# A change to a kernel

A Trainium2 kernel in raw Bass. Each change is traced through the code before it is run; then its result is given, and at the end why.

## The inputs

From the reference program:

~~~python
kernel_name = 'mk_gnn_resnorm_d4_gnn_r16_0a25a1'
~~~

The reference program's inputs, by name, type and shape:

~~~text
x: float32 [3125, 256]
src: int32 [53125]
dst: int32 [53125]
edge_type_3: int32 [53125]
edge_type_8: int32 [53125]
edge_weight: float32 [53125]
node_type_4: int32 [3125]
L0_gnn_W: float32 [256, 256]
L0_gnn_M: float32 [256, 256]
L1_gnn_W0: float32 [256, 256]
L1_gnn_al0: float32 [4, 64]
L1_gnn_ar0: float32 [4, 64]
L1_gnn_b0: float32 [256]
L1_gnn_W1: float32 [256, 256]
L1_gnn_al1: float32 [4, 64]
L1_gnn_ar1: float32 [4, 64]
L1_gnn_b1: float32 [256]
L2_gnn_W_Q: float32 [3, 4, 8, 32, 32]
L2_gnn_W_K: float32 [3, 4, 8, 32, 32]
L2_gnn_W_V: float32 [3, 4, 8, 32, 32]
L2_gnn_W_E: float32 [3, 3, 8, 32, 32]
L2_gnn_mu: float32 [3, 8, 3]
L2_gnn_Wo: float32 [3, 256, 256]
L2_gnn_bo: float32 [3, 256]
L2_gnn_ln1_g: float32 [3, 256]
L2_gnn_ln1_b: float32 [3, 256]
L2_gnn_ln2_g: float32 [3, 256]
L2_gnn_ln2_b: float32 [3, 256]
L2_gnn_w1: float32 [3, 256, 1024]
L2_gnn_b1: float32 [3, 1024]
L2_gnn_w2: float32 [3, 1024, 256]
L2_gnn_b2: float32 [3, 256]
L2_gnn_out_g: float32 [256]
L2_gnn_out_b: float32 [256]
L3_gnn_weight: float32 [8, 8192]
~~~

## The kernel

This version passes the check below. Parts that the changes do not touch are left out, as marked.

~~~python
from contextlib import ExitStack, contextmanager
import numpy as np
import concourse.bass as bass
from concourse import mybir
F32 = mybir.dt.float32
BF16 = mybir.dt.bfloat16
I32 = mybir.dt.int32
ALU = mybir.AluOpType
ACT = mybir.ActivationFunctionType
AX = mybir.AxisListType
P = 128
N = 3125
D = 256
E = 53125
T = -(-N // P)
# ... lines 16 to 18 left out
EP, EJ = 128, 416
RG, RP = 4, 104
SORT_J = 16
NSORT = EJ // SORT_J
EXTRA = EP * EJ - E
LASTCOL = EP - EXTRA
PAIRS = (E + 255 * T) // 256
# ... lines 26 to 43 left out
class Link:
    def __init__(self, eng, sem, idle=None):
        self.idle = idle
        self.eng, self.sem, self.base, self.n, self.i, self.per = eng, sem, 0, 0, None, 0
    def do(self, ins):
        ins.then_inc(self.sem, 1)
        self.n += 1
        return self.n
    def wait(self, at=None):
        v = self.base + (self.n if at is None else at)
        self.eng.wait_ge(self.sem, v if self.i is None else self.i * self.per + v)
    def step(self, ins):
        self.do(ins)
        self.wait()
    def alone(self):
        self.eng.sem_inc(self.idle, 1)
    @contextmanager
    def loop(self, count, per):
        self.base, self.n = self.base + self.n, 0
# ... lines 63 to 68 left out
def build(nc, io):
# ... lines 70 to 80 left out
    def keep(name, shape, dt=F32):
        return outer.enter_context(nc.sbuf_tensor(name, shape, dt))
    iota_row = keep("iota_row", [P, P])
    ident = keep("ident", [P, P])
# ... lines 85 to 87 left out
    X = keep("X", [P, T + 1, D])
# ... lines 89 to 91 left out
    tile_q = keep("tile_q", [1, PAIRS + 2], I32)
# ... lines 93 to 96 left out
    def stage():
        with nc.cleanup_on_exit():
            with ExitStack() as st:
                class S:
                    def sb(self, name, shape, dt=F32):
                        return st.enter_context(nc.sbuf_tensor(nc.make_name(name, True), shape, dt))
                    def ps(self, name, shape, dt=F32):
                        return st.enter_context(nc.psum_tensor(nc.make_name(name, True), shape, dt))
                    def sem(self, name):
                        return nc.alloc_semaphore(nc.make_name(name, True))
                yield S()
        nc.all_engine_barrier()
# ... lines 109 to 114 left out
    def bc(ap, axis, n):
        v = ap.unsqueeze(axis)
        shape = list(v.shape)
        shape[axis] = n
        return v.to_broadcast(shape)
    with stage() as s:
        s_c, s_z, s_i = s.sem("c"), s.sem("z"), s.sem("i")
        io_i = s.sb("io_i", [P, P], I32)
        io_p = s.sb("io_p", [P, 1], I32)
        with nc.Block() as blk:
            @blk.gpsimd
            def _(e):
                nc.gpsimd.iota(io_i[:, :], pattern=[[1, P]], base=0, channel_multiplier=0).then_inc(s_i, 1)
                nc.gpsimd.iota(io_p[:, :], pattern=[[0, 1]], base=0, channel_multiplier=1).then_inc(s_i, 1)
                nc.gpsimd.memset(ident[:, :], 0.0).then_inc(s_z, 1)
                e.wait_ge(s_z, 1)
                nc.gpsimd.affine_select(out=ident[:, :], in_=ident[:, :], compare_op=ALU.not_equal, fill=1.0,
                                        base=0, pattern=[[-1, P]], channel_multiplier=1).then_inc(s_c, 1)
            @blk.vector
            def _(e):
                nc.vector.memset(eps_c[:, :], EPS)
                nc.vector.memset(tile_q[:, PAIRS:], 0)
                nc.vector.memset(lo_s[:, CH:], -1.0)
                nc.vector.memset(X[:, T - 1:, :], 0.0)
                e.wait_ge(s_i, 2)
                nc.vector.tensor_copy(part_c[:, :], io_p[:, :])
                nc.vector.tensor_copy(iota_row[:, :], io_i[:, :])
                e.wait_ge(s_c, 1)
                nc.vector.tensor_copy(ident_b[:, :], ident[:, :])
    with ExitStack() as sorting:
        def skeep(name, shape, dt=F32):
            return sorting.enter_context(nc.sbuf_tensor(name, shape, dt))
# ... lines 147 to 149 left out
        with stage() as s:
# ... lines 151 to 155 left out
            s_in, s_p, s_r, s_v, s_t, s_pad, s_fill, s_d = (s.sem(n) for n in ("in", "p", "r", "v", "t", "pad", "fill", "d"))
            most, whole = (RG - 1) * RP * EP, (EJ - 1) * EP
            with nc.Block() as blk:
                @blk.scalar
                def _(e):
                    e.wait_ge(s_fill, 2)
                    for to, name in ((rows_i[:, 2, :], "edge_type_3"), (rows_i[:, 3, :], "edge_type_8"), (rows[:, F_W, :], "edge_weight")):
                        e.dma_start(to[:, 0:(RG - 1) * EP].rearrange("p (g e) -> p g e", g=RG - 1),
                                    io[name][0:most].rearrange("(g p e) -> p g e", g=RG - 1, p=RP)).then_inc(s_in, 16)
                        e.dma_start(to[0:RP - 1, (RG - 1) * EP:RG * EP],
                                    io[name][most:whole].rearrange("(p e) -> p e", p=RP - 1)).then_inc(s_in, 16)
                        e.dma_start(to[RP - 1:RP, (RG - 1) * EP:(RG - 1) * EP + LASTCOL],
                                    io[name][whole:E].unsqueeze(0)).then_inc(s_in, 16)
                    e.wait_ge(s_in, 240)
                    e.dma_start(X[:, 0:T - 1, :], io["x"][0:(T - 1) * P, :].rearrange("(t p) d -> p t d", p=P)
                                ).then_inc(s_d, 16)
                    e.dma_start(X[0:TAIL, T - 1, :], io["x"][(T - 1) * P:N, :]).then_inc(s_d, 16)
                    e.wait_ge(s_d, 32)
                @blk.sync
                def _(e):
                    def load(to, name):
                        e.dma_start(to[:, 0:(RG - 1) * EP].rearrange("p (g e) -> p g e", g=RG - 1),
                                    io[name][0:most].rearrange("(g p e) -> p g e", g=RG - 1, p=RP)).then_inc(s_in, 16)
                        e.dma_start(to[0:RP - 1, (RG - 1) * EP:RG * EP],
                                    io[name][most:whole].rearrange("(p e) -> p e", p=RP - 1)).then_inc(s_in, 16)
                        e.dma_start(to[RP - 1:RP, (RG - 1) * EP:(RG - 1) * EP + LASTCOL],
                                    io[name][whole:E].unsqueeze(0)).then_inc(s_in, 16)
                    e.wait_ge(s_fill, 2)
                    load(rows_i[:, 0, :], "src")
                    load(rows_i[:, 1, :], "dst")
                    e.wait_ge(s_p, 2)
                    e.dma_start(rec[0:CH * P, :].rearrange("(p c) f -> p (c f)", p=P), pad[:, :]).then_inc(s_pad, 16)
                    e.wait_ge(s_pad, 16)
                @blk.vector
                def _(e):
                    L = Link(e, s_v)
# ... lines 192 to 202 left out
                    L.do(nc.vector.tensor_scalar(tmp_i[:, 1, :], rows_i[:, 1, :], 7, None, ALU.logical_shift_right))
                    L.wait()
                    L.do(nc.vector.tensor_copy(rows[:, F_LO, :], tmp_i[:, 0, :]))
                    L.do(nc.vector.tensor_copy(rows[:, 6, :], tmp_i[:, 1, :]))
                    for k, f in ((2, F_I3), (3, F_I8)):
                        L.do(nc.vector.scalar_tensor_tensor(rows[:, f, :], rows_i[:, k, :], float(NP),
                                                            rows[:, F_SRC, :], ALU.mult, ALU.add))
                    L.wait()
                    e.sem_inc(s_r, 1)
                    for f in range(7):
                        e.wait_ge(s_t, f + 1)
                        o = hi_c[:, :] if f == 6 else R[:, :, f]
                        L.do(nc.vector.tensor_copy(o, ptr[f][:, 0:EJ]))
                    L.wait()
                    L.step(nc.vector.tensor_tensor(oh_hi[:, :, :], bc(iota_row[0:EP, 0:T], 1, EJ), bc(hi_c[:, :], 2, T),
                                                   ALU.is_equal))
                @blk.tensor
                def _(e):
                    e.wait_ge(s_r, 1)
                    for f in range(7):
                        for g in range(RG):
# ... lines 224 to 232 stand in the diff
            s_o, s_m, s_e = (s.sem(n) for n in ("o", "m", "e"))
            with nc.Block() as blk:
                @blk.vector
                def _(e):
                    e.sem_inc(s_m, 2)
                    def step(u, par, i):
                        e.wait_ge(s_m, u + 1)
                        nc.vector.tensor_tensor(oh[:, par, :, :], bc(iota_row[0:EP, :], 1, SORT_J),
                                                bc(R[:, bass.ds(u * SORT_J, SORT_J), F_LO], 2, P), ALU.is_equal
                                                ).then_inc(s_o, 1)
                    steps(e, NSORT, step)
                @blk.tensor
                def _(e):
                    def step(u, par, i):
                        e.wait_ge(s_o, u + 1)
                        e.wait_ge(s_e, u + 1)
                        for k in range(SORT_J):
                            last = nc.tensor.matmul(pc[par][:, k * T:(k + 1) * T], oh[:, par, k, :],
                                                    oh_hi[:, bass.ds(u * SORT_J + k, 1), :].rearrange("p a t -> p (a t)"),
                                                    start=True, stop=True)
                        last.then_inc(s_m, 1)
                    steps(e, NSORT, step)
                @blk.scalar
                def _(e):
# ... lines 257 to 263 stand in the diff
            tot = s.sb("tot", [P, T])
            base = s.sb("base", [P, T])
            pairs_i = s.sb("pairs_i", [P, T], I32)
            pairs = s.sb("pairs", [P, T])
# ... lines 268 to 320 stand in the diff
            oht = s.sb("oht", [P, SORT_J, P])
            tri = s.sb("tri", [EP, EP])
            eq = s.sb("eq", [EP, SORT_J, EP], BF16)
            dcol = s.sb("dcol", [EP, SORT_J])
            same = s.sb("same", [EP, SORT_J])
            sel = s.sb("sel", [EP, SORT_J, T])
            spos = s.sb("spos", [EP, SORT_J])
            slot = s.sb("slot", [EP, EJ], I32)
            beyond = s.sb("beyond", [EP, 1])
            W = s.sb("W", [P, 2, 2, D])
            xT = s.sb("xT", [P, 2, D])
            ys = s.sb("ys", [P, 2, D])
            beyond_h = s.sb("beyond_h", [P, D])
            ty_i = s.sb("ty_i", [T, P], I32)
            ty_r = s.sb("ty_r", [T, P])
            pt = [s.ps(f"pt{k}", [P, 8, P], BF16) for k in range(2)]
            pl = s.ps("pl", [EP, 512])
            px = s.ps("px", [P, 512])
            py = s.ps("py", [P, 512])
            pw = s.ps("pw", [P, 512])
            pty = s.ps("pty", [P, 512])
            s_tri, s_o, s_t, s_a, s_l, s_v, s_f, s_r, s_go, s_out = (
                s.sem(n) for n in ("tri", "o", "t", "a", "l", "v", "f", "r", "go", "out"))
            s_w, s_xt, s_xe, s_py, s_pw, s_ey, s_ew, s_ti, s_tz, s_tr, s_tt, s_ab = (
                s.sem(n) for n in ("w", "xt", "xe", "py", "pw", "ey", "ew", "ti", "tz", "tr", "tt", "ab"))
            s_d = [s.sem("d0"), s.sem("d1")]
            s_yo = [s.sem("yo0"), s.sem("yo1")]
            with nc.Block() as blk:
                @blk.sync
                def _(e):
                    def load(u):
                        if u >= 2:
                            e.wait_ge(s_f, u - 1)
                        n = SORT_J * EP if u < NSORT - 1 else SORT_J * EP - EXTRA
                        e.dma_start(drow[:, u % 2, :, :].rearrange("p j e -> p (j e)")[:, 0:n],
                                    io["dst"][u * SORT_J * EP:u * SORT_J * EP + n].unsqueeze(0)
# ... lines 357 to 376 left out
                def _(e):
                    def products(t):
                        if t == 0:
                            e.wait_ge(s_w, 32)
                        e.wait_ge(s_xe, t + 1)
                        for a, (bank, done, free) in enumerate(((pw, s_pw, s_ew), (py, s_py, s_ey))):
                            if t:
                                e.wait_ge(free, t)
                            for h in range(2):
                                last = nc.tensor.matmul(bank[:, 0:D], xT[:, t % 2, h * P:(h + 1) * P], W[:, a, h, :],
                                                        start=(h == 0), stop=(h == 1))
                            last.then_inc(done, 1)
                    for u in range(NSORT):
                        e.wait_ge(s_o, u + 1)
# ... lines 391 to 397 stand in the diff
                            e.wait_ge(s_xe, u)
                        for h in range(2):
# ... lines 400 to 406 stand in the diff
                                                    pref[:, :, u * SORT_J + k:u * SORT_J + k + 1].rearrange("p t a -> p (t a)"),
                                                    start=True, stop=True)
                        last.then_inc(s_l, 1)
                        if u:
                            products(u - 1)
                    products(NSORT - 1)
                @blk.scalar
                def _(e):
                    def rows(t):
                        e.wait_ge(s_pw, t + 1)
                        nc.scalar.copy(H[:, t, :] if t < T else beyond_h[:, :], pw[:, 0:D]).then_inc(s_ew, 1)
# ... lines 418 to 420 left out
                        nc.scalar.copy(ys[:, t % 2, :], py[:, 0:D]).then_inc(s_ey, 1)
                    for u in range(NSORT):
                        for k in range(SORT_J):
                            last = nc.scalar.activation(ab[:, k, :], iota_row[0:EP, :], ACT.Abs, scale=-1.0,
                                                        bias=R[:, u * SORT_J + k, F_LO:F_LO + 1])
                        last.then_inc(s_ab, 1)
                        e.wait_ge(s_ab, u + 1)
                        if u:
                            e.wait_ge(s_t, u)
                        nc.scalar.activation(oh[:, :, :], ab[:, :, :], ACT.Relu, scale=-1.0, bias=1.0).then_inc(s_o, 1)
                        e.wait_ge(s_t, u + 1)
                        for k in range(2):
                            last = nc.scalar.copy(oht[:, 8 * k:8 * k + 8, 0:EP], pt[k][:, :, 0:EP])
                        last.then_inc(s_a, 1)
                        e.wait_ge(s_xt, u + 1)
                        nc.scalar.copy(xT[:, u % 2, :], px[:, 0:D]).then_inc(s_xe, 1)
                        if u:
                            rows(u - 1)
                    rows(NSORT - 1)
                @blk.vector
# ... lines 441 to 451 stand in the diff
                        if u == 3:
                            e.wait_ge(s_tt, 1)
                            for t in range(NT):
                                L.do(nc.vector.tensor_scalar(masks[:, :, t], pty[:, 0:T], float(t), None, ALU.is_equal))
                        if last:
                            L.step(nc.vector.memset(drow[:, u % 2, SORT_J - 1, LASTCOL:EP], -1))
                        e.wait_ge(s_d[u % 2], u // 2 * 16 + 16)
                        for k in range(SORT_J):
                            L.do(nc.vector.scalar_tensor_tensor(eq[:, k, :], drow[:, u % 2, k, :], dcol[:, k:k + 1], tri[:, :],
                                                                ALU.is_equal, ALU.mult, accum_out=same[:, k:k + 1]))
                        e.wait_ge(s_l, u + 1)
                        L.step(nc.vector.tensor_tensor(sel[:, :, :], pl[:, 0:SORT_J * T].rearrange("p (j t) -> p j t", t=T),
                                                       oh_hi[:, j0:j0 + SORT_J, :], ALU.mult))
                        L.step(nc.vector.tensor_reduce(spos[:, :], sel[:, :, :], AX.X, ALU.add))
                        e.sem_inc(s_f, 1)
                        if last:
                            L.step(nc.vector.tensor_tensor(spos[:, SORT_J - 1:SORT_J], spos[:, SORT_J - 1:SORT_J], beyond[:, :],
                                                           ALU.add))
                        nc.vector.tensor_tensor(slot[:, j0:j0 + SORT_J], spos[:, :], same[:, :], ALU.add).then_inc(s_r, 1)
# ... lines 471 to 476 stand in the diff
                                            pattern=[[-1, EP]], channel_multiplier=1).then_inc(s_tri, 1)
                    nc.gpsimd.memset(beyond[:, :], 0.0).then_inc(s_tri, 1)
                    e.wait_ge(s_tri, 3)
                    nc.gpsimd.affine_select(out=beyond[:, :], in_=beyond[:, :], compare_op=ALU.is_gt, fill=float(CH * P),
                                            base=LASTCOL, pattern=[[0, 1]], channel_multiplier=-1).then_inc(s_tri, 1)
                    for u in range(NSORT):
                        e.wait_ge(s_r, u + 1)
                        e.sem_inc(s_go, 1)
                        for j in range(u * SORT_J, (u + 1) * SORT_J):
                            nc.gpsimd.indirect_dma_start(
                                out=rec, out_offset=bass.IndirectOffsetOnAxis(ap=slot[:, j:j + 1], axis=0),
                                in_=R[:, j, :], in_offset=None).then_inc(s_out, 16)
                    e.wait_ge(s_out, 16 * EJ)
# ... lines 490 to 496 left out
    def tiles_of(e_type, u):
        _, vals = nc.values_load_multi_w_load_instructions(
            tile_q[0:1, bass.ds(u * (BODY // 2), BODY // 2)], engines=[e_type], min_val=0, max_val=T - 1,
# ... lines 500 to 504 left out
    ORDER_V_SUMS = order("W0 t W1 A0 A1 W2 A2 A3 W3 B L A4 A5 A6 D1 A7 D2 D3")
    ORDER_T_DOTS = order("l G0 G1 Q2 G2 G3 Q3 G4 G5 N0 G6 C1 G7 N1 C2 C3 C4")
    ORDER_T_SUMS = order("l G0 G1 N0 G2 G3 N1 G4 C1 G5 G6 N2 G7 N3 C2 C3 C4")
    def attend(Qs, heads, row, at_k, idx, table, scratch, plus=None):
# ... lines 509 to 513 left out
        with stage() as s:
# ... lines 515 to 528 left out
            if plus is not None:
                bb = s.sb("bb", [P, D])
                s_bb = s.sem("bb")
# ... lines 532 to 536 left out
            (s_go, s_oh, s_ev, s_q, s_mul, s_red, s_T1, s_G, s_Gm, s_eg, s_sub, s_exp, s_T4, s_T5, s_fac, s_ex, s_m, s_pp,
             s_acc, s_d, s_ma, s_ab, s_ac) = (s.sem(n) for n in (
                 "go", "oh", "ev", "q", "mul", "red", "T1", "G", "Gm", "eg", "sub", "exp", "T4", "T5", "fac", "ex", "m", "pp",
                 "acc", "d", "ma", "ab", "ac"))
            s_g = [[s.sem(f"g{b}{q}") for q in range(NQ)] for b in range(RW)]
            s_lo = [s.sem(f"lo{k}") for k in range(LOB)]
            with nc.Block() as blk:
                @blk.sync
                def _(e):
                    if plus is not None:
                        e.dma_start(bb[:, :], plus[1].unsqueeze(0).to_broadcast([P, D])).then_inc(s_bb, 16)
                    for k in range(2 * NW):
                        if k >= LOB:
                            e.wait_ge(s_q, 2 * (k - LOB + 1))
                        e.dma_start(oht[:, k % LOB, :], lo_row[:, k * NHALF:(k + 1) * NHALF].to_broadcast([P, NHALF])
                                    ).then_inc(s_lo[k % LOB], 16)
                @blk.gpsimd
                def _(e):
                    for w in range(NW):
                        for q in range(NQ):
                            if w >= RW:
                                e.wait_ge(s_pp, (w + 2 - RW) * NPR + (2 * q + 2))
                                e.sem_inc(s_go, 1)
                            for c in range(4 * q, 4 * q + 4):
                                nc.gpsimd.indirect_dma_start(
                                    out=ring[:, w % RW, c, :], out_offset=None, in_=table,
                                    in_offset=bass.IndirectOffsetOnAxis(ap=idx[:, w * WC + c:w * WC + c + 1], axis=0)
                                    ).then_inc(s_g[w % RW][q], 16)
                @blk.tensor
                def _(e):
                    e.sem_inc(s_pp, 2 * NPR)
# ... lines 568 to 588 left out
                    def T1(w):
                        e.wait_ge(s_red, ((w + 1) * NQ + 2) if dots else w + 3)
                        nc.tensor.transpose(sc_t, scw[:, w % 2, :, :].rearrange("p h c -> p (h c)"), ident[:, :]).then_inc(s_T1, 1)
# ... lines 592 to 595 left out
                    def T4(w):
                        e.wait_ge(s_exp, w + 1)
                        nc.tensor.transpose(sc_t, S1, ident[:, :]).then_inc(s_T4, 1)
                        e.wait_ge(s_eg, w + 1)
                        nc.tensor.transpose(ex_t, S1, ident[:, :]).then_inc(s_T5, 1)
# ... lines 601 to 607 left out
                    def agg(w, p):
# ... lines 609 to 612 left out
                        e.wait_ge(s_m, w * NQ + p // 2 + 1)
# ... lines 614 to 637 left out
                def _(e):
# ... lines 639 to 656 left out
                    for w in range(NW):
# ... lines 658 to 668 left out
                        nc.scalar.copy(ring[:, w % RW, :, D:W8], ex_t.rearrange("p (h c) -> p c h", h=HD)).then_inc(s_ex, 1)
                @blk.vector
                def _(e):
                    C, M = Link(e, s_d), Link(e, s_ma)
                    e.sem_inc(s_mul, 2)
                    e.sem_inc(s_red, 2)
                    e.sem_inc(s_acc, 2)
                    C.do(nc.vector.memset(inF[:, :, :], -BIG))
                    C.do(nc.vector.memset(inR[:, :, :], -BIG))
                    C.wait()
# ... lines 679 to 682 left out
                    def dot(w, q):
# ... lines 684 to 686 left out
                        nc.vector.tensor_tensor(prod[:, q % 2, :, :], ring[:, w % RW, 4 * q:4 * q + 4, at_k:at_k + D],
                                                pq[q % 2][:, :].rearrange("p (c d) -> p c d", c=4), ALU.mult).then_inc(s_mul, 1)
                    def red(w, q):
                        e.wait_ge(s_mul, w * NQ + q + 3)
                        nc.vector.tensor_reduce(scw[:, w % 2, :, 4 * q:4 * q + 4].rearrange("p h c -> p c h"),
                                                prod[:, q % 2, :, :].rearrange("p c (h x) -> p c h x", h=HD),
                                                AX.X, ALU.add).then_inc(s_red, 1)
                    def leaky(w):
# ... lines 695 to 701 left out
                        nc.vector.scalar_tensor_tensor(sc, sc, 0.2, sc, ALU.mult, ALU.max).then_inc(s_red, 1)
# ... lines 703 to 712 left out
                    def D2(w):
                        C.wait()
                        C.do(nc.vector.transpose(at_c(inF, 2), two(FR[:, P - 1:P + 31])))
                        C.do(nc.vector.transpose(at_c(inR, 2), two(FR[:, P:P + 32])))
                        C.wait(3)
                        C.do(nc.vector.tensor_tensor_scan(flat(outF[:, :, :]), link[:, w, :], flat(inF[:, :, :]), -BIG,
                                                          ALU.add, ALU.max))
                        C.wait(4)
                        C.do(nc.vector.tensor_tensor_scan(flat(outR[:, :, :])[:, ::-1], link[:, w, :][:, ::-1],
                                                          flat(inR[:, :, :])[:, ::-1], -BIG, ALU.add, ALU.max))
                        C.wait(5)
                        C.do(nc.vector.transpose(two(colF[:, :]), at_c(outF, 1)))
                        C.wait(6)
                        C.do(nc.vector.transpose(two(colR[:, :]), at_c(outR, 3)))
                        C.do(nc.vector.tensor_copy(inF[:, :, 0], outF[:, :, 2 * WC]))
                        C.wait(7)
                        C.do(nc.vector.tensor_tensor_scan(F, pen[:, w, 0:P], sc_t, colF[:, 0:1], ALU.add, ALU.max))
                        C.do(nc.vector.tensor_tensor(dg[:, :], outF[:, :, 1], outR[:, :, 2], ALU.subtract))
                    def D3(w):
                        C.wait(10)
                        C.do(nc.vector.tensor_tensor_scan(R[:, ::-1], pen[:, w, 1:P + 1][:, ::-1], F[:, ::-1], colR[:, 0:1],
                                                          ALU.add, ALU.max))
                        C.wait(11)
                        nc.vector.scalar_tensor_tensor(G[:, :, :], bc(dg[:, :], 1, HD // 2), 0.0, mine[:, :, :], ALU.min, ALU.mult
                                                       ).then_inc(s_G, 1)
                        C.wait(12)
# ... lines 739 to 749 left out
                    def weigh(w, q):
# ... lines 751 to 754 left out
                        nc.vector.tensor_tensor(v, v, bc(ex, 3, D // heads), ALU.mult).then_inc(s_m, 1)
                    def add(w, tl, p):
                        if p == 0:
                            M.wait()
# ... lines 759 to 798 left out
    def sum_edges(idx, table, w_s=None, sort=False):
        with stage() as s:
# ... lines 801 to 804 left out
            s_oh, s_p, s_v, s_ab, s_rl, s_go = (s.sem(n) for n in ("oh", "p", "v", "ab", "rl", "go"))
            if sort:
# ... lines 807 to 818 left out
                s_in, s_t, s_w, s_x, s_gr, s_y, s_r, s_l, s_b, s_lo, s_src, s_los, s_h, s_ld = (s.sem(n) for n in (
# ... lines 820 to 824 left out
            s_g = [[s.sem(f"g{b}{k}") for k in range(BP)] for b in range(RB)]
# ... lines 826 to 831 left out
            with nc.Block() as blk:
# ... lines 833 to 850 left out
                def _(e):
                    if sort:
                        e.wait_ge(s_src, 1)
                    for p in range(PAIRS):
                        b, k = p // BP % RB, p % BP
                        if p >= RB * BP:
                            e.wait_ge(s_p, p + 1)
                            e.sem_inc(s_go, 1)
                        for c in range(2):
                            nc.gpsimd.indirect_dma_start(
                                out=ring[:, b, k, c, :], out_offset=None, in_=table,
                                in_offset=bass.IndirectOffsetOnAxis(ap=idx[:, 2 * p + c:2 * p + c + 1], axis=0)
                                ).then_inc(s_g[b][k], 16)
                @blk.tensor
                def _(e):
                    if sort:
                        e.wait_ge(s_in, 32)
                        for k, f in enumerate((F_SRC, F_LO, F_I3, F_I8, F_W, F_DST)):
# ... lines 869 to 872 left out
                            last.then_inc(s_t, 1)
# ... lines 874 to 885 left out
                    e.sem_inc(s_p, RB * BP)
                    def step(u, b, i):
                        e.wait_ge(s_oh, u + 1)
                        for k in range(BP):
                            bank = pp[b % 2 * BP + k]
                            e.wait_ge(s_g[b][k], i * 32 + 32)
                            e.wait_ge(s_v, u * BP + (k + 1))
                            for c in range(2):
                                last = nc.tensor.matmul(bank[:, 0:D], oh[:, b, 2 * k + c, :],
                                                        ring[:, b, k, c, :], start=(c == 0), stop=(c == 1))
                            last.then_inc(s_p, 1)
                    bodies(e, NBODY, step)
                @blk.scalar
                def _(e):
                    if sort:
                        nc.scalar.copy(acc[:, :, 0:D], H[:, :, :]).then_inc(s_h, 1)
# ... lines 902 to 904 left out
                        nc.scalar.copy(lo_b[0:LN[-1], LG - 1, :], col[0:LN[-1], LG - 1, :]).then_inc(s_lo, 1)
# ... lines 906 to 925 left out
                def _(e):
                    if sort:
# ... lines 928 to 940 left out
                        e.wait_ge(s_t, 1)
                        nc.vector.tensor_copy(src_i[:, 0:CH], pp[0][:, 0:CH]).then_inc(s_src, 1)
                        e.wait_ge(s_t, 2)
                        nc.vector.tensor_copy(lo_s[:, 0:CH], pp[1][:, 0:CH]).then_inc(s_los, 1)
                        for k, o in ((2, idx3_i), (3, idx8_c), (4, w_c), (5, dstc)):
                            e.wait_ge(s_t, k + 1)
# ... lines 947 to 949 left out
                        L.wait()
                        e.sem_inc(s_y, 1)
                        L.step(nc.vector.tensor_copy(dsth[:, :, :, :], bc(dstc[:, :].rearrange("p (w c) -> p w c", c=WC), 2, HD)))
                        e.sem_inc(s_x, 1)
# ... lines 954 to 961 left out
                        L.wait()
# ... lines 963 to 966 left out
                        L.wait()
                        e.sem_inc(s_l, 1)
# ... lines 969 to 972 left out
                        L.wait()
                        e.wait_ge(s_h, 1)
                    e.sem_inc(s_v, 2 * BP)
                    def step(u, b, i):
                        tl = tiles_of(mybir.EngineType.DVE, u)
                        for k in range(BP):
                            e.wait_ge(s_p, u * BP + (k + 1 + RB * BP))
                            e.wait_ge(s_v, u * BP + (k + 2 * BP))
                            a = acc[:, bass.ds(tl[k], 1), 0:D].rearrange("p a d -> p (a d)")
                            nc.vector.tensor_tensor(a, a, pp[b % 2 * BP + k][:, 0:D], ALU.add).then_inc(s_v, 1)
                    bodies(e, NBODY, step)
                    e.wait_ge(s_v, PAIRS + 2 * BP)
# ... lines 985 to 988 left out
    def z_stage(first, name, Qs):
        src = X if first else H
        ok = lambda t: 0 <= t < T
        with stage() as s:
# ... lines 993 to 998 left out
            s_o = [s.sem(f"o{k}") for k in range(3)]
# ... lines 1000 to 1008 left out
            (s_w, s_ww, s_v, s_va, s_sq, s_rs, s_x, s_t, s_xe, s_m, s_z, s_er, s_y, s_z0, s_ez) = (s.sem(n) for n in (
                "w", "ww", "v", "va", "sq", "rs", "x", "t", "xe", "m", "z", "er", "y", "z0", "ez"))
            with nc.Block() as blk:
                @blk.sync
                def _(e):
                    e.dma_start(W[:, :, 0:D], io["L1_gnn_W" + name].rearrange("(h p) m -> p h m", p=P)).then_inc(s_w, 16)
                    for j, a in enumerate(("al", "ar")):
                        e.dma_start(ab[:, j, :], io["L1_gnn_" + a + name].rearrange("h d -> (h d)").unsqueeze(0).to_broadcast([P, D])
                                    ).then_inc(s_w, 16)
                    for t in range(T):
                        e.wait_ge(s_z, t + 1)
                        e.dma_start(tab_z[t * P:(t + 1) * P, :], zs[:, t % 3, :]).then_inc(s_o[t % 3], 16)
                    for k in range(3):
                        e.wait_ge(s_o[k], 16 * len(range(k, T, 3)))
                @blk.gpsimd
                def _(e):
                    for t in range(T):
                        e.wait_ge(s_va if first else s_y, t + 1)
                        nc.gpsimd.memset(acc[:, t, :], 0.0)
                @blk.tensor
                def _(e):
                    for u in range(T + 1):
                        if ok(u):
# ... lines 1032 to 1036 left out
                            last.then_inc(s_t, 1)
                        t = u - 1
                        if ok(t):
# ... lines 1040 to 1047 left out
                            last.then_inc(s_m, 1)
                @blk.scalar
                def _(e):
                    for u in range(-1, T + 4):
# ... lines 1052 to 1061 left out
                        if ok(t):
                            e.wait_ge(s_t, t + 1)
                            if t >= 2:
                                e.wait_ge(s_m, t - 1)
                            nc.scalar.copy(xT[:, t % 2, :], px[t % 2][:, 0:D]).then_inc(s_xe, 1)
                        t = u - 3
                        if ok(t):
                            e.wait_ge(s_m, t + 1)
                            if t >= 3:
                                e.wait_ge(s_o[t % 3], 16 * (t // 3))
                            nc.scalar.copy(zs[:, t % 3, :], po[t % 2][:, 0:W8]).then_inc(s_z, 1)
                            nc.scalar.copy(er[:, t, :], po[t % 2][:, W8:WZ]).then_inc(s_er, 1)
                @blk.vector
                def _(e):
# ... lines 1076 to 1079 left out
                    for u in range(-1, T + 2):
                        if first:
# ... lines 1082 to 1086 left out
                            if ok(t):
# ... lines 1088 to 1091 left out
                                nc.vector.tensor_scalar(X[:, t, :], X[:, t, :], mv[:, t, 0:1], rs[:, t:t + 1],
                                                        ALU.subtract, ALU.mult).then_inc(s_x, 1)
# ... lines 1094 to 1106 left out
                        if u == 1:
# ... lines 1108 to 1113 left out
                            e.sem_inc(s_ww, 1)
# ... lines 1115 to 1132 left out
    def dense_stage(l, nxt, Qs=None, idx8_i=None, w_s=None):
        front, end = l is not None, nxt is None
        with stage() as s:
# ... lines 1136 to 1138 left out
            s_v, s_xm, s_f, s_xt, s_gm, s_kv, s_q, s_h, s_z = (s.sem(n) for n in (
                "v", "xm", "f", "xt", "gm", "kv", "q", "h", "z"))
            s_sq = s.sem("sq")
            if front:
# ... lines 1143 to 1159 left out
                (s_wo, s_gb, s_w1, s_w2, s_n, s_ta, s_xa, s_b, s_hb, s_pb, s_va, s_rc, s_l1, s_r1, s_tc, s_xc, s_d, s_ge, s_e,
                 s_pe) = (s.sem(n) for n in ("wo", "gb", "w1", "w2", "n", "ta", "xa", "b", "hb", "pb", "va", "rc", "l1", "r1",
                                             "tc", "xc", "d", "ge", "e", "pe"))
            else:
# ... lines 1164 to 1168 left out
                s_kx, s_y, s_z0, s_ez, s_va = (s.sem(n) for n in ("kx", "y", "z0", "ez", "va"))
            if not end:
# ... lines 1171 to 1180 left out
                s_wp, s_wq, s_mu, s_t, s_e2, s_m2, s_wt = (s.sem(n) for n in ("wp", "wq", "mu", "t", "e2", "m2", "wt"))
                s_o = [s.sem("o0"), s.sem("o1")]
                pt, po = tail[0], tail[1:4]
            else:
# ... lines 1185 to 1188 left out
                s_kx, s_w3, s_x, s_x3, s_y, s_fx, s_xx, s_g3, s_cd, s_ca = (
                    s.sem(n) for n in ("kx", "w3", "x", "x3", "y", "fx", "xx", "g3", "cd", "ca"))
                s_ho = [s.sem(f"ho{k}") for k in range(NHS)]
                pt, p3 = tail[0], tail[1:4]
# ... lines 1193 to 1202 left out
            with nc.Block() as blk:
                @blk.sync
                def _(e):
# ... lines 1206 to 1231 left out
                    else:
                        e.dma_start(X[:, 0:T, :].rearrange("p t d -> p (t d)"), keep_x).then_inc(s_kx, 16)
# ... lines 1234 to 1240 left out
                    for t in range(T):
# ... lines 1242 to 1244 left out
                        if not end:
# ... lines 1246 to 1248 left out
                            e.dma_start(o[:, :, 0:D], bc(w[:, 0, :], 1, NE)).then_inc(s_o[t % 2], 16)
# ... lines 1250 to 1264 left out
                def _(e):
# ... lines 1266 to 1268 left out
                    for u in steps_:
# ... lines 1270 to 1289 left out
                        if not end and ok(t):
# ... lines 1291 to 1293 left out
                            nc.gpsimd.tensor_tensor(
                                xm[:, t % 2, :, :, :], bc(H[:, t, :].rearrange("p (h x) -> p h x", h=HD), 2, NT),
                                bc(bc(masks[:, t, :], 1, HD), 3, HW), ALU.mult).then_inc(s_xm, 1)
                @blk.tensor
                def _(e):
# ... lines 1299 to 1307 left out
                    def B(t):
# ... lines 1309 to 1390 left out
                    for u in steps_:
                        if not end and u == 2:
                            e.wait_ge(s_wp, 16 * (NT + NE))
                            for h in range(HD):
                                last = nc.tensor.transpose(tail[h // 4][0:HW, (h % 4) * P:(h % 4 + 1) * P], WK[:, h, :], ident[:, :])
                                if h % 4 == 3:
                                    last.then_inc(s_t, 1)
# ... lines 1398 to 1436 left out
                def _(e):
                    def EA(t):
# ... lines 1439 to 1441 left out
                        nc.scalar.copy(xa[:, t % 2, :], pac[:, 0:D]).then_inc(s_xa, 1)
# ... lines 1443 to 1458 left out
                    def EC(t):
# ... lines 1460 to 1462 left out
                        nc.scalar.copy(xc[:, t % 2, :], pac[:, 0:D]).then_inc(s_xc, 1)
                    def EF(t, k):
# ... lines 1465 to 1467 left out
                        nc.scalar.copy(xT[:, t % 2, 4 * k:4 * k + 4, :].rearrange("p h n -> p (h n)"), pt[:, :]).then_inc(s_xt, 1)
# ... lines 1469 to 1476 left out
                    def EX(t):
# ... lines 1478 to 1480 left out
                        nc.scalar.copy(xx[:, t % 2, :], pt[:, 0:D]).then_inc(s_xx, 1)
# ... lines 1482 to 1488 left out
                    for u in steps_:
# ... lines 1490 to 1499 left out
                        if not end and u == 2:
                            for k in range(2):
                                e.wait_ge(s_t, k + 1)
# ... lines 1503 to 1530 left out
                def _(e):
                    L = Link(e, s_v)
                    def N(t):
                        nc.vector.tensor_tensor(acc[:, t, 0:D].rearrange("p (h x) -> p h x", h=HD),
                                                acc[:, t, 0:D].rearrange("p (h x) -> p h x", h=HD),
                                                bc(r[:, t, :], 2, HW), ALU.mult).then_inc(s_n, 1)
# ... lines 1537 to 1557 left out
                    for u in steps_:
# ... lines 1559 to 1561 left out
                        if not end and u == 4:
                            for k in range(2):
                                e.wait_ge(s_m2, k + 1)
                                nc.vector.tensor_tensor(
# ... lines 1566 to 1568 left out
                                    bc(mus[:, 4 * k:4 * k + 4, :], 3, HW), ALU.mult).then_inc(s_wt, 1)
                        if front:
# ... lines 1571 to 1592 left out
                            if k1 > k0:
                                L.wait()
# ... lines 1595 to 1670 left out
    def gnn3():
# ... lines 1672 to 1676 left out
        with stage() as s:
# ... lines 1678 to 1680 left out
            s_v, s_va, s_sq, s_rs, s_x, s_y, s_o = (s.sem(n) for n in ("v", "va", "sq", "rs", "x", "y", "o"))
# ... lines 1682 to 1685 left out
                def _(e):
                    for g in range(NG):
                        if g < NG - 1:
                            e.wait_ge(s_x, KT * g + KT)
                            e.dma_start(out[g * KT * P:(g + 1) * KT * P, :].rearrange("(t p) d -> p t d", p=P),
                                        X[:, g * KT:(g + 1) * KT, :]).then_inc(s_o, 16)
                        else:
                            e.wait_ge(s_x, T - OWN)
                            e.dma_start(out[g * KT * P:(T - OWN) * P, :].rearrange("(t p) d -> p t d", p=P),
                                        X[:, g * KT:T - OWN, :]).then_inc(s_o, 16)
                            e.wait_ge(s_y, OWN)
                            e.dma_start(out[(T - OWN) * P:(T - 1) * P, :].rearrange("(t p) d -> p t d", p=P),
                                        X[:, T - OWN:T - 1, :]).then_inc(s_o, 16)
                            e.dma_start(out[(T - 1) * P:N, :], X[0:TAIL, T - 1, :]).then_inc(s_o, 16)
                    e.wait_ge(s_o, 16 * (NG + 2))
                @blk.scalar
                def _(e):
                    def root(g):
                        e.wait_ge(s_va, KT * g + KT)
                        nc.scalar.activation(rs[:, g * KT:(g + 1) * KT], mv[:, g * KT:(g + 1) * KT, 1], ACT.Sqrt, bias=eps_c[:, :]
                                             ).then_inc(s_sq, 1)
                    def apply(g):
                        e.wait_ge(s_rs, 2 * g + 2)
                        for t in range(g * KT, min((g + 1) * KT, T - OWN)):
                            nc.scalar.activation(X[:, t, :], acc[:, t, 0:D], ACT.Identity, scale=rs[:, t:t + 1], bias=nb[:, t:t + 1]
                                                 ).then_inc(s_x, 1)
                    for g in range(NG):
                        root(g)
                        if g:
                            apply(g - 1)
                    apply(NG - 1)
# ... lines 1717 to 1763 left out
~~~

## The check

Each version is built for the chip and then run in the instruction-level simulator with its race detector on. The run must end, and the outputs must be finite and agree with the reference within bounds. A version can fail by a data race, a semaphore race, a deadlock, NaN or inf, wrong values, a read of memory that it has not written, or a refusal by the build. The simulator fills memory that was never written with NaN and refuses most reads of bytes that still belong to an earlier tile. The race detector takes semaphore waits and drains, with what follows from them, as order. Queue order serves between TensorE's matmuls and transposes, except in the row-tile case below; on another engine it does not order a compute instruction's write after an earlier compute instruction's read, whatever the distance. It also counts as data races, when nothing orders them, two engines on one PSUM bank and 32-partition quadrant, reads included; two matmuls from different row tiles of one tiling mode into one bank and quadrant; and two Pool instructions in which different Q7 cores both read or both write the same 16 partitions, the cores being counted from each operand's start partition. A wait on an engine's compute instruction covers its earlier compute instructions. Most reads of SBUF or PSUM bytes last written under another tensor's name are refused, padding included.

## Change 1, to the kernel above

~~~diff
--- before.py
+++ after.py
@@ -224,9 +224,7 @@
                             last = nc.tensor.transpose(ptr[f][:, g * RP:(g + 1) * RP],
                                                        rows[:, f, g * EP:(g + 1) * EP], ident[0:RP, 0:RP])
                         last.then_inc(s_t, 1)
-        pref = skeep("pref", [P, T, EJ])
-        counting = ExitStack()
-        cnt = counting.enter_context(nc.sbuf_tensor("cnt", [P, T, EJ], F32))
+        pref = skeep("pref", [P, T, EJ + 1])
         with stage() as s:
             oh = s.sb("oh", [EP, 2, SORT_J, P], BF16)
             pc = [s.ps(f"pc{k}", [P, 512]) for k in range(2)]
@@ -257,7 +255,7 @@
                     e.sem_inc(s_e, 2)
                     def step(u, par, i):
                         e.wait_ge(s_m, u + 3)
-                        nc.scalar.copy(cnt[:, :, bass.ds(u * SORT_J, SORT_J)],
+                        nc.scalar.copy(pref[:, :, bass.ds(u * SORT_J + 1, SORT_J)],
                                        pc[par][:, 0:SORT_J * T].rearrange("p (j t) -> p t j", t=T)).then_inc(s_e, 1)
                     steps(e, NSORT, step)
         with stage() as s:
@@ -268,53 +266,11 @@
             pend = s.sb("pend", [P, T + 1])
             upper = s.sb("upper", [P, P])
             ones = s.sb("ones", [P, P])
-            q_i = s.sb("q_i", [1, PAIRS], I32)
-            q_f = s.sb("q_f", [1, PAIRS])
-            q_ge = pref[0:1, :, :].rearrange("p t j -> p (t j)")[:, 0:PAIRS * T].rearrange("p (q t) -> p q t", t=T)
-            pt = s.ps("pt", [P, 512])
-            s_v, s_u, s_t, s_m = (s.sem(n) for n in ("v", "u", "t", "m"))
-            with nc.Block() as blk:
-                @blk.gpsimd
-                def _(e):
-                    nc.gpsimd.memset(upper[:, :], 1.0).then_inc(s_u, 1)
-                    nc.gpsimd.memset(ones[:, :], 1.0).then_inc(s_u, 1)
-                    nc.gpsimd.iota(q_i[:, :], pattern=[[1, PAIRS]], base=0, channel_multiplier=0).then_inc(s_u, 1)
-                    e.wait_ge(s_u, 3)
-                    nc.gpsimd.affine_select(out=upper[:, :], in_=upper[:, :], compare_op=ALU.is_gt, fill=0.0,
-                                            base=0, pattern=[[1, P]], channel_multiplier=-1).then_inc(s_u, 1)
-                @blk.tensor
-                def _(e):
-                    e.wait_ge(s_u, 4)
-                    e.wait_ge(s_t, 1)
-                    nc.tensor.matmul(pt[:, 0:T], upper[:, :], tot[:, :], start=True, stop=True)
-                    nc.tensor.matmul(pt[:, T:2 * T], ones[:, :], tot[:, :], start=True, stop=True).then_inc(s_m, 1)
-                @blk.vector
-                def _(e):
-                    L = Link(e, s_v)
-                    nc.vector.tensor_reduce(tot[:, :], cnt[:, :, :], AX.X, ALU.add).then_inc(s_t, 1)
-                    e.wait_ge(s_m, 1)
-                    L.step(nc.vector.tensor_scalar(pairs_i[:, :], pt[:, T:2 * T], 255.0, None, ALU.add))
-                    L.step(nc.vector.tensor_scalar(pairs_i[:, :], pairs_i[:, :], 8, None, ALU.logical_shift_right))
-                    L.do(nc.vector.tensor_copy(pairs[:, :], pairs_i[:, :]))
-                    L.do(nc.vector.memset(base[:, :], 0.0))
-                    L.do(nc.vector.memset(pend[:, :], 0.0))
-                    L.wait()
-                    L.step(nc.vector.tensor_tensor_scan(pend[:, 1:T + 1], base[:, :], pairs[:, :], 0.0, ALU.add, ALU.add))
-                    L.do(nc.vector.scalar_tensor_tensor(base[:, :], pend[:, 0:T], 256.0, pt[:, 0:T], ALU.mult, ALU.add))
-                    e.wait_ge(s_u, 4)
-                    L.do(nc.vector.tensor_copy(q_f[:, :], q_i[:, :]))
-                    L.wait()
-                    L.step(nc.vector.tensor_tensor(q_ge, bc(q_f[:, :], 2, T), bc(pend[0:1, 1:T + 1], 1, PAIRS), ALU.is_ge))
-                    L.step(nc.vector.tensor_reduce(q_f[:, :], q_ge, AX.X, ALU.add))
-                    L.do(nc.vector.tensor_scalar(tile_q[:, 0:PAIRS], q_f[:, :], float(T - 1), None, ALU.min))
-                    L.wait()
-                    L.step(nc.vector.tensor_copy(pref[:, :, 0], base[:, :]))
-                    for t in range(T):
-                        L.do(nc.vector.tensor_tensor_scan(pref[:, t, 1:EJ], cnt[:, t, 0:EJ - 1], cnt[:, t, 0:EJ - 1],
-                                                          base[:, t:t + 1], ALU.add, ALU.max))
-                    L.wait()
-        counting.close()
-        with stage() as s:
+            q_i = s.sb("q_i", [T, PAIRS], I32)
+            q_f = s.sb("q_f", [T, PAIRS])
+            own = s.sb("own", [T, T])
+            ends = s.sb("ends", [T, 1])
+            s_vp, s_up, s_tp, s_mp, s_pr, s_qt, s_qm = (s.sem(n) for n in ("vp", "up", "tp", "mp", "pr", "qt", "qm"))
             drow = s.sb("drow", [EP, 2, SORT_J, EP], I32)
             ab = s.sb("ab", [EP, SORT_J, P], BF16)
             oh = s.sb("oh", [EP, SORT_J, P], BF16)
@@ -391,7 +347,16 @@
                         for k in range(SORT_J):
                             last = nc.tensor.transpose(pt[k // 8][:, k % 8, 0:EP], oh[:, k, :], ident_b[0:EP, 0:EP])
                         last.then_inc(s_t, 1)
+                        if u == 0:
+                            e.wait_ge(s_up, 4)
+                            e.wait_ge(s_tp, 1)
+                            nc.tensor.matmul(pty[:, 0:T], upper[:, :], tot[:, :], start=True, stop=True)
+                            nc.tensor.matmul(pty[:, T:2 * T], ones[:, :], tot[:, :], start=True, stop=True).then_inc(s_mp, 1)
+                        if u == 1:
+                            e.wait_ge(s_qt, 1)
+                            nc.tensor.matmul(pty[0:1, 0:PAIRS], ones[0:T, 0:1], q_f[:, :], start=True, stop=True).then_inc(s_qm, 1)
                         if u == 2:
+                            e.wait_ge(s_qt, 2)
                             e.wait_ge(s_tr, 1)
                             nc.tensor.transpose(pty[:, 0:T], ty_r[:, :], ident[0:T, 0:T]).then_inc(s_tt, 1)
                         if u:
@@ -400,7 +365,9 @@
                             last = nc.tensor.transpose(px[:, h * P:(h + 1) * P], X[:, u, h * P:(h + 1) * P], ident[:, :])
                         last.then_inc(s_xt, 1)
                         e.wait_ge(s_a, u + 1)
-                        if u:
+                        if u == 0:
+                            e.wait_ge(s_pr, 1)
+                        else:
                             e.wait_ge(s_f, u)
                         for k in range(SORT_J):
                             last = nc.tensor.matmul(pl[:, k * T:(k + 1) * T], oht[:, k, 0:EP],
@@ -441,11 +408,36 @@
                 def _(e):
                     L = Link(e, s_v)
                     nc.vector.memset(ty_i[:, :], 0).then_inc(s_tz, 1)
+                    B = Link(e, s_vp)
+                    nc.vector.tensor_reduce(tot[:, :], pref[:, :, 1:EJ + 1], AX.X, ALU.add).then_inc(s_tp, 1)
+                    B.do(nc.vector.memset(base[:, :], 0.0))
+                    B.do(nc.vector.memset(pend[:, :], 0.0))
+                    e.wait_ge(s_mp, 1)
+                    B.step(nc.vector.tensor_scalar(pairs_i[:, :], pty[:, T:2 * T], 255.0, None, ALU.add))
+                    B.step(nc.vector.tensor_scalar(pairs_i[:, :], pairs_i[:, :], 8, None, ALU.logical_shift_right))
+                    B.step(nc.vector.tensor_copy(pairs[:, :], pairs_i[:, :]))
+                    B.step(nc.vector.tensor_tensor_scan(pend[:, 1:T + 1], base[:, :], pairs[:, :], 0.0, ALU.add, ALU.add))
+                    B.step(nc.vector.scalar_tensor_tensor(base[:, :], pend[:, 0:T], 256.0, pty[:, 0:T], ALU.mult, ALU.add))
+                    for t in range(T):
+                        B.do(nc.vector.tensor_tensor_scan(pref[:, t, 1:EJ], pref[:, t, 1:EJ], pref[:, t, 1:EJ],
+                                                          base[:, t:t + 1], ALU.add, ALU.max))
+                    nc.vector.tensor_copy(pref[:, :, 0], base[:, :])
+                    B.wait()
+                    e.sem_inc(s_pr, 1)
                     e.wait_ge(s_tri, 4)
                     for u in range(NSORT):
                         j0 = u * SORT_J
                         last = u == NSORT - 1
                         L.step(nc.vector.tensor_copy(dcol[:, :], R[:, j0:j0 + SORT_J, F_DST]))
+                        if u == 0:
+                            e.wait_ge(s_up, 4)
+                            B.do(nc.vector.tensor_tensor(own[:, :], pend[0:T, 1:T + 1], ident[0:T, 0:T], ALU.mult))
+                            B.step(nc.vector.tensor_copy(q_f[:, :], q_i[:, :]))
+                            B.step(nc.vector.tensor_reduce(ends[:, :], own[:, :], AX.X, ALU.add))
+                            nc.vector.tensor_scalar(q_f[:, :], q_f[:, :], ends[:, 0:1], None, ALU.is_ge).then_inc(s_qt, 1)
+                        if u == 2:
+                            e.wait_ge(s_qm, 1)
+                            nc.vector.tensor_scalar(tile_q[:, 0:PAIRS], pty[0:1, 0:PAIRS], float(T - 1), None, ALU.min).then_inc(s_qt, 1)
                         if u == 1:
                             e.wait_ge(s_ti, 32)
                             nc.vector.tensor_copy(ty_r[:, :], ty_i[:, :]).then_inc(s_tr, 1)
@@ -471,6 +463,12 @@
                     e.wait_ge(s_r, NSORT)
                 @blk.gpsimd
                 def _(e):
+                    nc.gpsimd.memset(upper[:, :], 1.0).then_inc(s_up, 1)
+                    nc.gpsimd.memset(ones[:, :], 1.0).then_inc(s_up, 1)
+                    nc.gpsimd.iota(q_i[:, :], pattern=[[1, PAIRS]], base=0, channel_multiplier=0).then_inc(s_up, 1)
+                    e.wait_ge(s_up, 3)
+                    nc.gpsimd.affine_select(out=upper[:, :], in_=upper[:, :], compare_op=ALU.is_gt, fill=0.0,
+                                            base=0, pattern=[[1, P]], channel_multiplier=-1).then_inc(s_up, 1)
                     nc.gpsimd.memset(tri[:, :], 1.0).then_inc(s_tri, 1)
                     e.wait_ge(s_tri, 1)
                     nc.gpsimd.affine_select(out=tri[:, :], in_=tri[:, :], compare_op=ALU.is_gt, fill=0.0, base=0,
~~~

### Trace

1. The hunks in order.
   - Allocation: `pref` grows from [P, T, 416] to [P, T, 417]; `cnt` and its ExitStack go.
   - Counting stage: ScalarE writes `pref[:, :, u*16+1 ...]` instead of `cnt`.
   - Middle stage: its blocks and the stage boundary go. `q_i` and `q_f` become [T, PAIRS]; `own` and `ends` are new, as are semaphores `s_vp, s_up, s_tp, s_mp, s_pr, s_qt, s_qm`. PSUM `pt` of one bank goes.
   - TensorE: two matmuls into `pty` at u=0, one at u=1, a wait `s_qt` 2 at u=2, and a wait on `s_pr` before the first `pl` matmuls.
   - VectorE: the `B` chain before the loop, `own/q_f/ends` at u=0, `tile_q` at u=2.
   - GpSimd: `upper`, `ones`, `q_i` under `s_up`.

2. Constants: T = 25, EJ = 416, SORT_J = 16, NSORT = 26, and PAIRS = (53125+6375)//256 = 232. The counting copies write columns 1..16 at u=0, 209..224 at u=13 and 401..416 at u=25. The reduce over `pref[:, :, 1:EJ + 1]` therefore reads 416 written columns. The old count j stands at column j+1, and the stage barrier orders these writes before the reduce.

3. Does the in-place scan shift the prefix? `pref[:, t, 1:EJ]` covers columns 1..415, holding counts 0..414. Column 1 becomes base + count 0 and column 415 becomes base + the sum of counts 0..414. The old scan wrote the same. With a non-negative state, add followed by max against the count leaves the sum. Each element is read and written at one address. Columns 0..415 serve the `pl` matmuls; column 416 is only totalled.

4. Is the reduce of `pref` ordered before the scans overwrite it? The reduce increments `s_tp`; later `B.step` waits on later VectorE instructions, and such a wait covers earlier ones. The first, after `e.wait_ge(s_mp, 1)`, waits for 3. The scans come after, so this closes. The memsets of `base` and `pend`, counts 1 and 2, are also covered before the scan reads them.

5. `base` and `pend` chain: steps raise `s_vp` to 3, 4, 5, 6, 7. `base` is rewritten at 7 after the `pend` scan at 6 has been waited on. The 25 scans raise it to 32. Each scan reads `base` after the wait for 7. Nothing later rewrites `base`.

6. Who publishes column 0 of `pref`? After the scans the code has `nc.vector.tensor_copy(pref[:, :, 0], base[:, :])`, with no `then_inc` and not through `B.do`. Then `B.wait()` waits for `s_vp` >= 32, which the last scan meets. That scan stands before the copy, so the wait covers all 25 scans but not the copy.

7. Does `e.sem_inc(s_pr, 1)` cover the copy? It is a separate instruction behind it. The Trainium skill's PSUM page says that an increment on a sequencer instruction fires once prior instructions are dispatched, and is no completion signal; the increment must be attached to the producer or to a drain. No drain is printed. Other such increments printed here, for example `L.wait()` then `e.sem_inc(s_r, 1)`, follow a wait that covers the last producer.

8. Does another wait on the reader's side close it? TensorE at u=0 waits `s_o` 1 (ScalarE), `s_up` 4 (GpSimd), `s_tp` 1 (the earlier reduce), `s_a` 1 (ScalarE), `s_pr` 1. For k=0 it reads `pref[:, :, 0:1]`, precisely the column that the copy writes. The VectorE step on `dcol` with `s_v` comes after the copy, but TensorE does not wait on it at u=0. ScalarE's printed waits for the first pass are `s_ab`, `s_t`, `s_xt`, none of them a VectorE completion after the copy. The few left-out lines of the rows function run later, for tile 0 at u=1. So the write and the read of column 0 are unordered.

9. Could the values be right all the same? The copy is only 25 elements, and it may land in time, but the detector asks for order through waits or drains. The column was also never written earlier under the name `pref`, so a read that came ahead would not see `base` there. The race stands on every schedule as an unordered pair.

10. `pty` traffic: the two u=0 matmuls end in `s_mp`, which VectorE awaits before reading. At u=1 TensorE waits `s_qt` 1, attached to a VectorE op after the `pty` readers. At u=2 it waits `s_qt` 2, attached to the `tile_q` read of `pty`. The type-code read at u=3 waits `s_tt`. No bank conflict is left there.

11. Waits in a circle? TensorE u=1 needs `s_qt` 1, issued in VectorE u=0 before its wait for `s_l` 1. VectorE u=2 needs `s_qm`, issued in TensorE u=1, and gives `s_qt` 2 before asking for `s_l` 3. Both progress. GpSimd's `s_up` increments wait for no other engine.

12. Query values: `own` masks `pend[0:T, 1:T+1]` with the identity, so `ends` on partition t is pend[t+1]. The ones column sums 25 comparisons per query into `pty[0:1, 0:232]`, equal to the old reduce. `q_i` is ready by `s_up` 4; the `q_f` step also covers `own`. Operands are fp32, GpSimd touches no PSUM, and 232 columns fit a bank. PSUM printed here is 2+5 = 7 banks.

13. SBUF: `cnt` is gone, but the small count tensors now share the last stage, roughly 4 KiB of growth there. The full total cannot be formed from the printed lines, and nothing printed points to an overflow.

14. Weighing: the arithmetic, bank use and wait cycles close. The uncovered copy of column 0 against TensorE's first `pl` matmul is certain to be unordered. The forecast is a data race.

Verdict before the run: it fails with a data race (chance of passing: 4 in 100).

### Result

The version failed with a data race.

~~~text
RaceCondition: Single-core race (core 0)
READ(pref) without proper synchronization with prior op WRITE(pref) which is DVE instruction #89, but this READ is only synchronized with DVE instructions through #88.
Prior Instruction I-2852 : DVE TensorCopy out=[dt.float32@pref_set:[[10425, 128], [417, 25]]] in=[dt.float32@base_698_set:[[25, 128], [1, 25]]] 
Current Instruction I-905 :  PE Matmult wait:S[pr_712]>=1 out=[dt.float32@pl_735_set:[[512, 128], [1, 25]]] in=[dt.float32@pref_set:[[10425, 128], [417, 25]], dt.float32@oht_718_set:[[2048, 128], [1, 128]]] start_tensor_calc=True stop_tensor_calc=True tile_size=(128, 128) tile_position=(0, 0) 
~~~

## Trying a fix

Steps 6 to 8 found this fault: DVE #89 is the `tensor_copy` into `pref[:, :, 0]`, reading `base_698`. The PE matmul into `pl_735` waits only for `pr_712` >= 1, which covers DVE through #88, the last scan. The copy has to be counted in `s_vp` before `B.wait()`.

~~~diff
--- before.py
+++ after.py
@@ -422,5 +422,5 @@
                         B.do(nc.vector.tensor_tensor_scan(pref[:, t, 1:EJ], pref[:, t, 1:EJ], pref[:, t, 1:EJ],
                                                           base[:, t:t + 1], ALU.add, ALU.max))
-                    nc.vector.tensor_copy(pref[:, :, 0], base[:, :])
+                    B.do(nc.vector.tensor_copy(pref[:, :, 0], base[:, :]))
                     B.wait()
                     e.sem_inc(s_pr, 1)
~~~

With `B.do` the copy raises `s_vp` to 33 and `B.wait()` waits for 33, so `s_pr` follows the copy as well as the 25 scans. The later `B` counts move up by one on their own. No space changes and no new wait crosses engines. The remaining risk is a second fault that the first one hid: the early `q_f` and `pty` traffic, the `s_qt` increments, or the reuse of `ones` and `q_i`. Traced through, these appear ordered. Chance of passing: 85 in 100.

The patched version passed the check.

The run confirms that counting the copy in `B` orders it before the first `pl` matmuls, and that no second fault hid behind it in the check; the patched version was not run on a chip. The patch cures the fault. No part of the change is taken back.

## Why change 1 failed

The deciding rule is on the Trainium skill's PSUM page: a sequencer increment waits only for the dispatch of earlier instructions, so the completion increment belongs on the producer or on a drain. A separate increment such as `e.sem_inc(s_pr, 1)` serves only behind an explicit drain or a wait that covers the producer, the latter as in the patched version. Before the change, `L.step` on this copy and a stage boundary stood between it and the matmuls. By the same rule a chip can read column 0 before the copy has landed, which would give wrong slots for the scatter; this was not run.

The trace in hindsight. Steps 6 to 8 decided it, and they hold. Step 8 touched the left-out lines of `rows`, but ScalarE first calls that function at u=1, behind its wait for `s_xt` 2, which TensorE raises only after its first `pl` matmuls, so no TensorE wait before those matmuls rests on it. Step 13 left the SBUF total open; the patched version differs only in the increment and passed, so the space, the `pty` hand-offs and the wait cycles of steps 10 to 13 are settled for the check. No second fault was named.

To carry over. When a stage boundary is replaced by a counted wait and a separate `sem_inc`, check that the count reaches the last producer. A wait on an engine's compute instruction covers its earlier compute instructions, counted or not, but none behind it.
